# A change to a kernel

A Trainium2 kernel in raw Bass. Each change is traced through the code before it is run; then its result is given, and at the end why.

## The kernel

This version passes the check below.

~~~python
from contextlib import ExitStack
import numpy as np
import concourse.bass as bass
from concourse import mybir
F32 = mybir.dt.float32
BF16 = mybir.dt.bfloat16
ALU = mybir.AluOpType
ACT = mybir.ActivationFunctionType
AX = mybir.AxisListType
BN_EPS = 1e-5
OFFSET = 2.0 ** -18
PEDESTAL = OFFSET ** 2
BETA_BOUND = (1e-6 + PEDESTAL) ** 0.5
GAMMA_BOUND = PEDESTAL ** 0.5
SLOTS = 3
QUARTERS = 4
UP_LEFT, UP, UP_RIGHT, LEFT = range(4)
TAPS = 4
TAP_ROW = {UP_LEFT: 0, UP: 0, UP_RIGHT: 0, LEFT: 1}
TAP_FROM = {UP_LEFT: (0, -1), UP: (0, 0), UP_RIGHT: (1, 0), LEFT: (0, -1)}
TAP_TO = {UP_LEFT: (1, 0), UP: (0, 0), UP_RIGHT: (0, -1), LEFT: (1, 0)}
ACT_TAPS = ((UP,), (UP,), ())
PE_TAPS = ((), (), (UP, LEFT))
TAPS_UNIT = 3
FETCHES = (((0, 0), (0, 1), (0, 2)), ((1, 0), (1, 1), (1, 2)), ((2, 0), (2, 1), (2, 2), (3, 0)), ((3, 1), (3, 2)))
FETCH_FROM = 2
def conv_gdn(nc, x, par, biasrow, out, widths):
    B, C, H, W = out.shape
    QR = H // QUARTERS
    CD = C // SLOTS
    P = C + CD
    ROWS = QR + 1
    UR = 8
    UNITS = QR // UR
    N = UR * W
    BANK = 512
    G = P // TAPS
    BIAS_PARTS = 3
    CUT = QR // 2
    PIECES = [(h, s) for h in range(2) for s in range(SLOTS)]
    UNITS_ALL = B * UNITS
    BLOCKS = UNITS_ALL * SLOTS
    YS, WORKS = 9, 10
    DIAGONALS = [(s, tap) for s in range(SLOTS) for tap in PE_TAPS[s]]
    LOADS = 2 * 16
    LAST_PIECE = len(PIECES) - 1
    POOL_ON_ACT = ((0, "all"), (2, "all"), (4, "all"), (LAST_PIECE, "top"))
    POOL_ON_DVE = ((1, "all"), (3, "all"), (LAST_PIECE, "end"))
    ACT_POOLS = len(POOL_ON_ACT)
    WAKING = 6
    LAST = BLOCKS - SLOTS
    FOURTH = BLOCKS
    HALF = N // 2
    LAST_PARTS = ((LAST, 0, N), (LAST + 1, 0, N), (LAST + 2, 0, HALF), (LAST + 2, HALF, N), (FOURTH, 0, HALF), (FOURTH, HALF, N))
    assert P == 128 and N % BANK == 0
    ctx = ExitStack()
    with ctx:
        def sb(name, shape, dt=F32):
            return ctx.enter_context(nc.sbuf_tensor(name, shape, dt))
        def sem(name):
            return ctx.enter_context(nc.semaphore(name))
        ximg = sb("ximg", [P, 2, SLOTS, ROWS * W])
        y = sb("y", [P, YS, N])
        work = sb("work", [P, WORKS, N])
        sqd = sb("sqd", [C, 2, N])
        pool_out = sb("pool_out", [P, (QR - CUT + 1) * W], BF16)
        part = sb("part", [P, len(PIECES) + 1])
        taps = sb("taps", [P, 2 * SLOTS * TAPS])
        diag = sb("diag", [P, 2, len(DIAGONALS), P])
        ident = sb("ident", [P, P])
        hid = sb("hid", [P, TAPS])
        bnw = sb("bnw", [P, 6])
        own_tap = sb("own_tap", [P, TAPS])
        beta_e = sb("beta_e", [P, SLOTS])
        gam_e = sb("gam_e", [C, C])
        par_s = sb("par_s", [P, par.shape[1]])
        w1r = sb("w1r", [P, SLOTS, TAPS, G])
        bias_f = sb("bias_f", [BIAS_PARTS * 32, 2, SLOTS * P])
        bias_b = sb("bias_b", [BIAS_PARTS * 32, SLOTS * P], BF16)
        bias_p = sb("bias_p", [BIAS_PARTS * 32, SLOTS, P], BF16)
        ones = sb("ones", [BIAS_PARTS * 32, BANK], BF16)
        warm = sb("warm", [P, 1])
        at = 0
        cols = {}
        for name, n in widths:
            cols[name] = par_s[:, at:at + n]
            at += n
        w1_s = cols["w1"].rearrange("p (s r) -> p s r", s=SLOTS)
        w2_s = cols["w2"].rearrange("p (s m) -> p s m", s=SLOTS)
        bias_s, bnp, beta_s, gam_s = cols["bias"], cols["bn"], cols["beta"], cols["gamma"][0:C]
        R = w1_s.shape[2]
        fourth = sqd[:, 1]
        acc = ctx.enter_context(nc.psum_tensor("acc", [P, 2, N], F32))
        den = ctx.enter_context(nc.psum_tensor("den", [P, 2, N], F32))
        par_loaded = sem("par_loaded")
        bias_loaded = sem("bias_loaded")
        x_loaded = [sem(f"x_loaded{i}") for i in range(len(PIECES))]
        warm_set = sem("warm_set")
        warmed = sem("warmed")
        bias_zeroed = sem("bias_zeroed")
        ident_zeroed = sem("ident_zeroed")
        ident_ready = sem("ident_ready")
        own_tap_written = sem("own_tap_written")
        var_ready = sem("var_ready")
        bn_root = sem("bn_root")
        const_step = sem("const_step")
        consts_ready = sem("consts_ready")
        bias_split = sem("bias_split")
        pooled_act = sem("pooled_act")
        pooled_dve = sem("pooled_dve")
        hid_summed = sem("hid_summed")
        hid_normed = sem("hid_normed")
        hid_ready = sem("hid_ready")
        taps_summed = sem("taps_summed")
        taps_ready = sem("taps_ready")
        diag_ready = sem("diag_ready")
        based_act = sem("based_act")
        based_pe = sem("based_pe")
        tap_added = sem("tap_added")
        convolved = sem("convolved")
        squared = sem("squared")
        squared_pool = sem("squared_pool")
        d_moved = [sem(f"d_moved{i}") for i in range(2)]
        fourth_moved = sem("fourth_moved")
        summed = sem("summed")
        normed = sem("normed")
        scaled = sem("scaled")
        scaled_dve = sem("scaled_dve")
        stored = [sem(f"stored{i}") for i in range(WORKS)]
        def place(n):
            t, s = divmod(n, SLOTS)
            b, u = divmod(t, UNITS)
            return b, u, s
        def act_taps(n):
            return (UP,) if n < SLOTS or n >= LAST else ACT_TAPS[n % SLOTS]
        def pe_taps(n):
            return () if n < SLOTS or n >= LAST else PE_TAPS[n % SLOTS]
        def dve_taps(n):
            return [tap for tap in (UP_LEFT, LEFT, UP_RIGHT) if tap not in pe_taps(n)]
        def based(n):
            return sum(bool(act_taps(k)) for k in range(n + 1))
        def based_on_pe(n):
            return sum(bool(pe_taps(k)) for k in range(n + 1))
        def dve_adds(n):
            return sum(len(dve_taps(k)) - 1 for k in range(n + 1))
        def sums_pools(t):
            return t % UNITS < TAPS_UNIT and t // UNITS < B - 1
        def on_pool(n):
            t, s = divmod(n, SLOTS)
            return n < LAST and (s == 0 or s == 1 and sums_pools(t))
        def squares(n):
            return sum(on_pool(k) == on_pool(n) for k in range(n + 1))
        def sums(n):
            return acc[:, n % 2]
        def d_count(t):
            return (t // 2 + 1) * 16 * SLOTS
        def img(b):
            return ximg[:, b % 2]
        def in_rows(ap):
            return ap.rearrange("p (r c) -> p r c", c=W)
        def tap_in(n, tap):
            b, u, s = place(n)
            at = (TAP_ROW[tap] + u * UR) * W
            lo, hi = TAP_FROM[tap]
            return in_rows(img(b)[:, s, at:at + N])[:, :, lo:W + hi]
        def tap_to(ap, tap):
            lo, hi = TAP_TO[tap]
            return in_rows(ap)[:, :, lo:W + hi]
        def tap_w(b, s, tap):
            at = ((b % 2) * SLOTS + s) * TAPS + tap
            return taps[:, at:at + 1]
        def result(n):
            return y[:, n % YS]
        def held(n):
            return work[:, n % WORKS]
        def last_result(n):
            return fourth if n == FOURTH else result(n)[0:C]
        def last_den(n):
            return sums(LAST + 1)[0:C] if n == FOURTH else den[0:C, n % 2]
        def hid_in(n):
            return den[:, n % 2, 0:1]
        def taps_in(n):
            return den[:, n % 2, BANK:BANK + SLOTS * TAPS]
        def piece_rows(h):
            return (0, CUT) if h == 0 else (CUT, ROWS)
        def at(t, s):
            return t * SLOTS + s
        def hid_place(t):
            return at(t - 1, 0)
        def load_rows(sp, b, s, top, end):
            i = PIECES.index((int(top >= CUT), s))
            rows = x[b, s, P * W * top:P * W * end].rearrange("(p f) -> p f", p=P)
            sp.dma_start(img(b)[:, s, top * W:end * W], rows).then_inc(x_loaded[i], 16)
        def load_piece(sp, b, i):
            h, s = PIECES[i]
            r0, r1 = piece_rows(h)
            load_rows(sp, b, s, r0, r0 + UR)
            load_rows(sp, b, s, r0 + UR, r1)
        def load_second(sp, i):
            if i >= SLOTS:
                sp.wait_ge(convolved, 2 * (i - SLOTS) + 2)
            sp.wait_ge(x_loaded[i], LOADS)
            load_piece(sp, 1, i)
        def load_next(sp, b, u, s):
            last_user = (b * UNITS + u) * SLOTS + s
            sp.wait_ge(convolved, 2 * last_user + 2)
            sp.wait_ge(x_loaded[PIECES.index((u // 2, s))], LOADS * (b + 2))
            load_rows(sp, b + 2, s, u * UR, (u + 1) * UR if u < UNITS - 1 else ROWS)
        def fetches(t):
            b, k = divmod(t - FETCH_FROM, UNITS)
            return [(b, u, s) for u, s in FETCHES[k]] if 0 <= b < B - 2 else []
        def store(sp, n):
            if not 0 <= n < LAST:
                return
            b, u, s = place(n)
            sp.wait_ge(scaled, n + 1)
            r = s * QR + u * UR
            sp.dma_start(out[b, :, r:r + UR, :].rearrange("c r w -> c (r w)"), held(n)[0:C]).then_inc(stored[n % WORKS], 16)
            r = SLOTS * QR + u * UR
            sp.dma_start(out[b, s * CD:(s + 1) * CD, r:r + UR, :].rearrange("c r w -> c (r w)"),
                         held(n)[C:P]).then_inc(stored[n % WORKS], 16)
        def move_fourth(sp, n):
            s = n - LAST
            sp.wait_ge(convolved, 2 * n + 2)
            sp.wait_ge(summed, LAST - SLOTS)
            sp.dma_start(fourth[s * CD:(s + 1) * CD], result(n)[C:P]).then_inc(fourth_moved, 16)
        def store_last(sp, k):
            n, lo, hi = LAST_PARTS[k]
            r = (n - LAST) * QR + (UNITS - 1) * UR
            sp.wait_ge(scaled_dve, k + 1)
            sp.dma_start(out[B - 1, :, r + lo // W:r + hi // W, :].rearrange("c r w -> c (r w)"),
                         held(n)[0:C, lo:hi]).then_inc(stored[n % WORKS], 16)
        def stores(n):
            return 2 if n < LAST else sum(n == m for m, _, _ in LAST_PARTS)
        def wait_stored(engine, n):
            if n >= WORKS:
                engine.wait_ge(stored[n % WORKS], 32 * (n // WORKS))
        def wait_squared(engine, n):
            engine.wait_ge(squared_pool if on_pool(n) else squared, squares(n))
        def first_rows(i, part_of):
            r0, r1 = piece_rows(PIECES[i][0])
            r0, mid = max(r0, 1), (r0 + r1) // 2
            return {"all": (r0, r1), "top": (r0, mid), "end": (mid, r1)}[part_of]
        def pool_on_act(act, b, i, part_of, k):
            r0, r1 = first_rows(i, part_of)
            act.wait_ge(x_loaded[i], LOADS * (b + 1))
            if k > 0:
                act.wait_ge(pooled_act, k)
            src = img(b)[:, PIECES[i][1], r0 * W:r1 * W]
            nc.scalar.activation(pool_out[:, 0:(r1 - r0) * W], src, ACT.Copy,
                                 accum_out=part[:, i:i + 1]).then_inc(pooled_act, 1)
        def pool_next(act, t, k):
            b, u = divmod(t, UNITS)
            if b < B - 1 and u < TAPS_UNIT:
                i = 2 * u + k
                pool_on_act(act, b + 1, i, "all", ACT_POOLS + b * len(PIECES) + 2 * u + (1 - k))
        def pools_done(b):
            return ACT_POOLS + b * len(PIECES)
        def hidden(act, b, n):
            act.wait_ge(hid_summed, b + 1)
            nc.scalar.activation(bnw[:, 5:6], hid_in(n), ACT.Identity, bias=bnw[:, 1:2], scale=bnw[:, 0:1]).then_inc(hid_normed, 1)
            act.wait_ge(hid_normed, b + 1)
            nc.scalar.activation(hid[:, :], own_tap[:, :], ACT.Relu, scale=bnw[:, 5:6]).then_inc(hid_ready, 1)
        def read_taps(act, b, n):
            act.wait_ge(taps_summed, b + 1)
            half = SLOTS * TAPS
            nc.scalar.copy(taps[:, (b % 2) * half:(b % 2 + 1) * half], taps_in(n)).then_inc(taps_ready, 1)
            act.wait_ge(taps_ready, b + 1)
        def diagonals(act, b):
            for k, (s, tap) in enumerate(DIAGONALS):
                nc.scalar.activation(diag[:, b % 2, k], ident[:, :], ACT.Copy, scale=tap_w(b, s, tap)).then_inc(diag_ready, 1)
        def base_on_act(act, n):
            if n >= BLOCKS or not act_taps(n):
                return
            b, u, s = place(n)
            if n >= 2:
                act.wait_ge(convolved, 2 * (n - 2) + 2)
            nc.scalar.activation(in_rows(sums(n)), tap_in(n, UP), ACT.Identity,
                                 bias=bias_s[:, s:s + 1], scale=tap_w(b, s, UP)).then_inc(based_act, 1)
        def square(act, n):
            if not 0 <= n < LAST or on_pool(n):
                return
            act.wait_ge(convolved, 2 * n + 2)
            wait_stored(act, n)
            nc.scalar.activation(held(n), result(n), ACT.Square).then_inc(squared, 1)
        def move_d(act, n):
            if not 0 <= n < LAST:
                return
            t, s = divmod(n, SLOTS)
            wait_squared(act, n)
            if t >= 2:
                act.wait_ge(summed, (t - 2) * SLOTS + SLOTS)
            act.dma_start(sqd[s * CD:(s + 1) * CD, t % 2], held(n)[C:P]).then_inc(d_moved[t % 2], 16)
        def square_last(act, k):
            n, lo, hi = LAST_PARTS[k]
            if n == FOURTH:
                act.wait_ge(fourth_moved, 16 * SLOTS)
            else:
                act.wait_ge(convolved, 2 * n + 2)
            wait_stored(act, n)
            nc.scalar.activation(held(n)[0:C, lo:hi], last_result(n)[:, lo:hi], ACT.Square).then_inc(squared, 1)
        def rsqrt(act, n):
            if not 0 <= n < LAST:
                return
            act.wait_ge(summed, n + 1)
            s = n % SLOTS
            nc.scalar.activation(held(n), den[:, n % 2], ACT.Abs_reciprocal_sqrt, bias=beta_e[:, s:s + 1]).then_inc(normed, 1)
        def rsqrt_last(act, k):
            n, lo, hi = LAST_PARTS[k]
            act.wait_ge(summed, LAST + k + 1)
            nc.scalar.activation(held(n)[0:C, lo:hi], last_den(n)[:, lo:hi], ACT.Abs_reciprocal_sqrt,
                                 bias=beta_e[0:C, 0:1]).then_inc(normed, 1)
        def hidden_sum(n, s, col, first, last):
            return nc.tensor.matmul(hid_in(n), w1r[:, s].rearrange("p t g -> p (t g)"), col, start=first, stop=last)
        def keep_awake(n):
            for _ in range(WAKING):
                nc.tensor.matmul(den[:, n % 2, 0:BANK], bias_p[:, 0], ones[:, :], start=True, stop=True)
        def first_hidden_sums(pe):
            end = len(PIECES)
            order = ((0, pooled_act, 1), (2, pooled_act, 2), (1, pooled_dve, 1), (4, pooled_act, 3),
                     (3, pooled_dve, 2), (LAST_PIECE, pooled_act, 4), (end, pooled_dve, 3))
            for k, (i, pooled, count) in enumerate(order):
                pe.wait_ge(pooled, count)
                ins = hidden_sum(1, PIECES[min(i, LAST_PIECE)][1], part[:, i:i + 1], k == 0, k == len(order) - 1)
                if k == 2:
                    keep_awake(0)
            ins.then_inc(hid_summed, 1)
        def hidden_sums(pe, b, n):
            pe.wait_ge(pooled_act, pools_done(b))
            pe.wait_ge(normed, n - 1)
            for i, (_, s) in enumerate(PIECES):
                ins = hidden_sum(n, s, part[:, i:i + 1], i == 0, i == LAST_PIECE)
            ins.then_inc(hid_summed, 1)
        def tap_sums(pe, b, n):
            pe.wait_ge(hid_ready, b + 1)
            for s in range(SLOTS):
                ins = nc.tensor.matmul(taps_in(n)[:, s * TAPS:(s + 1) * TAPS], w2_s[:, s], hid[:, :], start=True, stop=True)
            ins.then_inc(taps_summed, 1)
        def base_on_pe(pe, n):
            if n >= BLOCKS or not pe_taps(n):
                return
            b, u, s = place(n)
            added = list(pe_taps(n))
            pe.wait_ge(diag_ready, (b + 1) * len(DIAGONALS))
            if act_taps(n):
                pe.wait_ge(based_act, based(n))
            elif n >= 2:
                pe.wait_ge(convolved, 2 * (n - 2) + 2)
            rows = BANK // W
            for j in range(N // BANK):
                dst = sums(n)[:, j * BANK:(j + 1) * BANK]
                if not act_taps(n):
                    nc.tensor.matmul(dst, bias_p[:, s], ones[:, :], start=True, stop=False)
                for tap in added:
                    ins = nc.tensor.matmul(tap_to(dst, tap), diag[:, b % 2, DIAGONALS.index((s, tap))],
                                           tap_in(n, tap)[:, j * rows:(j + 1) * rows], start=False, stop=tap == added[-1])
            ins.then_inc(based_pe, 1)
        def denominators(pe, n):
            if not 0 <= n < LAST:
                return
            t, s = divmod(n, SLOTS)
            wait_squared(pe, n)
            pe.wait_ge(d_moved[t % 2], d_count(t))
            if n >= 2:
                pe.wait_ge(normed, n - 1)
            if n == 1:
                pe.wait_ge(taps_ready, 1)
            for j in range(0, N, BANK):
                for g in range(SLOTS):
                    own = slice(g * CD, (g + 1) * CD)
                    nc.tensor.matmul(den[own, n % 2, j:j + BANK], gam_e[:, own], held(n)[0:C, j:j + BANK], start=True, stop=True)
                ins = nc.tensor.matmul(den[C:P, n % 2, j:j + BANK], gam_e[:, s * CD:(s + 1) * CD],
                                       sqd[:, t % 2, j:j + BANK], start=True, stop=True)
            ins.then_inc(summed, 1)
        def denominators_last(pe, k):
            n, lo, hi = LAST_PARTS[k]
            pe.wait_ge(squared, squares(LAST - 1) + k + 1)
            if n == FOURTH:
                pe.wait_ge(convolved, 2 * (LAST + 1) + 2)
            elif lo == 0:
                pe.wait_ge(normed, n - 1)
            for j in range(lo, hi, BANK):
                ins = nc.tensor.matmul(last_den(n)[:, j:j + BANK], gam_e[:, :], held(n)[0:C, j:j + BANK], start=True, stop=True)
            ins.then_inc(summed, 1)
        def pool_on_dve(dve, i, part_of):
            r0, r1 = first_rows(i, part_of)
            col = len(PIECES) if part_of == "end" else i
            dve.wait_ge(x_loaded[i], LOADS)
            nc.vector.reduce_sum(part[:, col:col + 1], img(0)[:, PIECES[i][1], r0 * W:r1 * W], AX.X).then_inc(pooled_dve, 1)
        def add_tap(n, tap, src, dst):
            b, u, s = place(n)
            return nc.vector.scalar_tensor_tensor(out=tap_to(dst, tap), in0=tap_in(n, tap), scalar=tap_w(b, s, tap),
                                                  in1=tap_to(src, tap), op0=ALU.mult, op1=ALU.add)
        def conv(dve, n):
            b, u, s = place(n)
            *first, last = dve_taps(n)
            if pe_taps(n):
                dve.wait_ge(based_pe, based_on_pe(n))
            else:
                dve.wait_ge(based_act, based(n))
            if (u, s) == (0, 0):
                dve.wait_ge(taps_ready, b + 1)
            for k, tap in enumerate(first):
                add_tap(n, tap, sums(n), sums(n)).then_inc(tap_added, 1)
                dve.wait_ge(tap_added, dve_adds(n) - len(first) + k + 1)
            if n >= YS:
                dve.wait_ge(scaled, n - YS + 1)
            add_tap(n, last, sums(n), result(n)).then_inc(convolved, 1)
            edge = slice(W - 1, W) if last == UP_RIGHT else slice(0, 1)
            nc.vector.tensor_copy(in_rows(result(n))[:, :, edge], in_rows(sums(n))[:, :, edge]).then_inc(convolved, 1)
        def scale_last(dve, k):
            n, lo, hi = LAST_PARTS[k]
            dve.wait_ge(normed, LAST + k + 1)
            part_of = held(n)[0:C, lo:hi]
            nc.vector.tensor_tensor(part_of, last_result(n)[:, lo:hi], part_of, ALU.mult).then_inc(scaled_dve, 1)
        def square_on_pool(pool, n):
            if not 0 <= n < LAST or not on_pool(n):
                return
            pool.wait_ge(convolved, 2 * n + 2)
            wait_stored(pool, n)
            nc.gpsimd.tensor_tensor(held(n), result(n), result(n), ALU.mult).then_inc(squared_pool, 1)
        def scale(pool, n):
            if not 0 <= n < LAST:
                return
            pool.wait_ge(normed, n + 1)
            nc.gpsimd.tensor_tensor(held(n), result(n), held(n), ALU.mult).then_inc(scaled, 1)
        block = ctx.enter_context(nc.Block())
        @block.sync
        def _(sp):
            for i in range(len(PIECES)):
                load_piece(sp, 0, i)
            for i in range(len(PIECES)):
                load_second(sp, i)
            for t in range(UNITS_ALL - 1):
                for b, u, s in fetches(t):
                    load_next(sp, b, u, s)
                store(sp, at(t - 2, 1))
                store(sp, at(t - 2, 2))
                store(sp, at(t - 1, 0))
            store(sp, LAST - 5)
            move_fourth(sp, LAST)
            store(sp, LAST - 4)
            move_fourth(sp, LAST + 1)
            move_fourth(sp, LAST + 2)
            for n in range(LAST - 3, LAST):
                store(sp, n)
            for k in range(len(LAST_PARTS)):
                store_last(sp, k)
            for k in range(WORKS):
                sp.wait_ge(stored[k], 16 * sum(stores(n) for n in range(k, FOURTH + 1, WORKS)))
        @block.scalar
        def _(act):
            act.dma_start(par_s[:, :], par[:, :]).then_inc(par_loaded, 16)
            act.wait_ge(bias_zeroed, 1)
            for i in range(BIAS_PARTS):
                act.dma_start(bias_f[32 * i:32 * i + 1, 0], biasrow[:, :]).then_inc(bias_loaded, 16)
            act.wait_ge(warm_set, 1)
            nc.scalar.activation(warm[:, :], warm[:, :], ACT.Abs_reciprocal_sqrt).then_inc(warmed, 1)
            act.wait_ge(var_ready, 1)
            nc.scalar.activation(bnw[:, 3:4], bnw[:, 2:3], ACT.Abs_reciprocal_sqrt).then_inc(bn_root, 1)
            for k, (i, part_of) in enumerate(POOL_ON_ACT):
                pool_on_act(act, 0, i, part_of, k)
            act.wait_ge(own_tap_written, TAPS + 1)
            act.wait_ge(consts_ready, 1)
            hidden(act, 0, 1)
            act.wait_ge(ident_ready, 1)
            read_taps(act, 0, 1)
            base_on_act(act, 0)
            base_on_act(act, 1)
            diagonals(act, 0)
            base_on_act(act, 2)
            for t in range(UNITS_ALL - 1):
                b, u = divmod(t, UNITS)
                chain = u == TAPS_UNIT and b < B - 1
                move_d(act, at(t - 1, 2))
                rsqrt(act, at(t - 2, 2))
                pool_next(act, t, 1)
                if chain:
                    hidden(act, b + 1, hid_place(t))
                square(act, at(t, 1))
                pool_next(act, t, 0)
                if chain:
                    read_taps(act, b + 1, hid_place(t))
                    diagonals(act, b + 1)
                base_on_act(act, at(t + 1, 0))
                rsqrt(act, at(t - 1, 0))
                move_d(act, at(t, 0))
                square(act, at(t, 2))
                rsqrt(act, at(t - 1, 1))
                move_d(act, at(t, 1))
                if t == UNITS_ALL - 2:
                    move_d(act, LAST - 1)
                base_on_act(act, at(t + 1, 1))
            rsqrt(act, LAST - SLOTS - 1)
            base_on_act(act, LAST + 2)
            square_last(act, 0)
            rsqrt(act, LAST - 3)
            square_last(act, 1)
            rsqrt(act, LAST - 2)
            rsqrt(act, LAST - 1)
            square_last(act, 2)
            square_last(act, 3)
            rsqrt_last(act, 0)
            rsqrt_last(act, 1)
            square_last(act, 4)
            square_last(act, 5)
            for k in range(2, len(LAST_PARTS)):
                rsqrt_last(act, k)
        @block.tensor
        def _(pe):
            pe.wait_ge(consts_ready, 1)
            pe.wait_ge(bias_split, 1)
            first_hidden_sums(pe)
            tap_sums(pe, 0, 1)
            for t in range(UNITS_ALL):
                b, u = divmod(t, UNITS)
                chain = u == TAPS_UNIT and b < B - 1
                for s in range(SLOTS):
                    denominators(pe, at(t - 2, s))
                if chain:
                    hidden_sums(pe, b + 1, hid_place(t))
                base_on_pe(pe, at(t, 2))
                if chain:
                    tap_sums(pe, b + 1, hid_place(t))
                    pe.wait_ge(taps_ready, b + 2)
            pe.wait_ge(normed, LAST - SLOTS - 1)
            keep_awake(LAST - SLOTS)
            for n in range(LAST - SLOTS, LAST):
                denominators(pe, n)
            for k in range(len(LAST_PARTS)):
                denominators_last(pe, k)
        @block.vector
        def _(dve):
            nc.vector.memset(warm[:, :], 1.0).then_inc(warm_set, 1)
            nc.vector.memset(w1r[:, :], 0.0)
            nc.vector.memset(ones[:, :], 1.0)
            nc.vector.memset(bias_f[:, :], 0.0).then_inc(bias_zeroed, 1)
            dve.wait_ge(par_loaded, 16)
            nc.vector.tensor_scalar(bnw[:, 2:3], bnp[:, 3:4], BN_EPS, None, ALU.add).then_inc(var_ready, 1)
            step = [0]
            def chained(ins):
                step[0] += 1
                ins.then_inc(const_step, 1)
                dve.wait_ge(const_step, step[0])
            chained(nc.vector.tensor_scalar(gam_s, gam_s, GAMMA_BOUND, None, ALU.max))
            chained(nc.vector.tensor_tensor(gam_e[:, :], gam_s, gam_s, ALU.mult))
            chained(nc.vector.tensor_scalar(gam_e[:, :], gam_e[:, :], PEDESTAL, None, ALU.subtract))
            chained(nc.vector.tensor_scalar(beta_s, beta_s, BETA_BOUND, None, ALU.max))
            chained(nc.vector.tensor_tensor(beta_e[:, :], beta_s, beta_s, ALU.mult))
            chained(nc.vector.tensor_scalar(beta_e[:, :], beta_e[:, :], PEDESTAL, None, ALU.subtract))
            for t in range(TAPS):
                chained(nc.vector.tensor_copy(w1r[:, :, t, 0:R], w1_s))
            dve.wait_ge(bn_root, 1)
            v, r, q = bnw[:, 2:3], bnw[:, 3:4], bnw[:, 4:5]
            for _ in range(2):
                chained(nc.vector.tensor_tensor(q, r, r, ALU.mult))
                chained(nc.vector.tensor_tensor(q, q, v, ALU.mult))
                chained(nc.vector.tensor_scalar(q, q, -0.5, 1.5, ALU.mult, ALU.add))
                chained(nc.vector.tensor_tensor(r, r, q, ALU.mult))
            chained(nc.vector.tensor_tensor(r, r, bnp[:, 0:1], ALU.mult))
            chained(nc.vector.tensor_tensor(q, r, bnp[:, 2:3], ALU.mult))
            chained(nc.vector.tensor_tensor(bnw[:, 1:2], bnp[:, 1:2], q, ALU.subtract))
            nc.vector.tensor_scalar(bnw[:, 0:1], r, 1.0 / (H * W), None, ALU.mult).then_inc(consts_ready, 1)
            dve.wait_ge(bias_loaded, 16 * BIAS_PARTS)
            b_at, rest, part_b = bias_f[:, 0], bias_f[:, 1], bias_b[:, :]
            for i in range(BIAS_PARTS):
                chained(nc.vector.tensor_copy(part_b, b_at))
                row = slice(32 * i, 32 * i + 32)
                ins = nc.vector.tensor_copy(bias_p[row].rearrange("p s m -> p (s m)"), bias_b[row])
                if i < BIAS_PARTS - 1:
                    chained(ins)
                    chained(nc.vector.tensor_tensor(rest, b_at, part_b, ALU.subtract))
                    chained(nc.vector.tensor_copy(b_at, rest))
            ins.then_inc(bias_split, 1)
            for i, part_of in POOL_ON_DVE:
                pool_on_dve(dve, i, part_of)
            for n in range(BLOCKS):
                conv(dve, n)
            for k in range(len(LAST_PARTS)):
                scale_last(dve, k)
        @block.gpsimd
        def _(pool):
            nc.gpsimd.memset(ident[:, :], 0.0).then_inc(ident_zeroed, 1)
            nc.gpsimd.memset(own_tap[:, :], 0.0).then_inc(own_tap_written, 1)
            for t in range(TAPS):
                pool.wait_ge(own_tap_written, t + 1)
                nc.gpsimd.memset(own_tap[t * G:(t + 1) * G, t:t + 1], 1.0).then_inc(own_tap_written, 1)
            pool.wait_ge(own_tap_written, TAPS + 1)
            pool.wait_ge(ident_zeroed, 1)
            nc.gpsimd.affine_select(out=ident[:, :], in_=ident[:, :], compare_op=ALU.not_equal, fill=1.0, base=0,
                                    pattern=[[-1, P]], channel_multiplier=1).then_inc(ident_ready, 1)
            for t in range(-1, UNITS_ALL):
                square_on_pool(pool, at(t + 1, 0))
                scale(pool, at(t - 1, 1))
                square_on_pool(pool, at(t + 1, 1))
                scale(pool, at(t - 1, 2))
                scale(pool, at(t, 0))
def kernel(x, L0_conv_w1, L0_conv_gamma, L0_conv_beta, L0_conv_running_mean, L0_conv_running_var, L0_conv_w2,
           L0_conv_b2, L0_conv_bias, L1_conv_beta, L1_conv_gamma):
    import concourse.bacc as bacc
    from concourse.bass_utils import run_bass_kernel_spmd
    w1t, w2, gammat = np.asarray(L0_conv_w1).T, np.asarray(L0_conv_w2), np.asarray(L1_conv_gamma).T
    C, R = w1t.shape
    CD, G, taps = C // SLOTS, 128 // TAPS, w2.reshape(C, -1, R)
    def by_slots(a):
        return np.stack([np.concatenate([a, a[s * CD:(s + 1) * CD]]) for s in range(SLOTS)], 1)
    w2_rows = np.zeros((TAPS, G, C), np.float32)
    w2_rows[:, :R] = taps[:, :TAPS].transpose(1, 2, 0)
    w2_rows[:, R] = np.asarray(L0_conv_b2).reshape(C, -1)[:, :TAPS].T
    bn = np.zeros((TAPS, G, 4), np.float32)
    for i, a in enumerate((L0_conv_gamma, L0_conv_beta, L0_conv_running_mean, L0_conv_running_var)):
        bn[:, :R, i] = np.asarray(a)
    bn[:, R, 1] = 1.0
    bias = by_slots(np.asarray(L0_conv_bias).reshape(-1, 1))
    fields = {
        "w1": by_slots(w1t).reshape(128, -1),
        "w2": by_slots(w2_rows.reshape(128, C).T).transpose(2, 1, 0).reshape(128, -1),
        "bias": bias.reshape(128, SLOTS),
        "bn": bn.reshape(128, 4),
        "beta": by_slots(np.asarray(L1_conv_beta).reshape(-1, 1)).reshape(128, SLOTS),
        "gamma": np.pad(gammat, ((0, CD), (0, 0))),
    }
    rows = np.pad(np.asarray(x), ((0, 0), (0, 0), (1, 0), (0, 0)))
    B, _, H, W = x.shape
    QR, UR = H // QUARTERS, 8
    slots = [np.concatenate([rows[:, :, s * QR:s * QR + QR + 1], rows[:, s * CD:(s + 1) * CD, SLOTS * QR:]], 1)
             for s in range(SLOTS)]
    chunks = [np.stack([a[:, :, r:r + UR + (r + UR == QR)].reshape(B, -1) for a in slots], 1) for r in range(0, QR, UR)]
    arrays = {
        "x": np.ascontiguousarray(np.concatenate(chunks, 2)),
        "par": np.ascontiguousarray(np.concatenate(list(fields.values()), 1)),
        "biasrow": np.ascontiguousarray(bias.reshape(128, SLOTS).T.reshape(1, -1)),
    }
    nc = bacc.Bacc("TRN2", target_bir_lowering=False, num_devices=1)
    aps = {n: nc.dram_tensor(f"in_{n}", a.shape, F32, kind="ExternalInput").ap() for n, a in arrays.items()}
    out = nc.dram_tensor("out_y", x.shape, F32, kind="ExternalOutput").ap()
    conv_gdn(nc, out=out, widths=[(name, a.shape[1]) for name, a in fields.items()], **aps)
    r = run_bass_kernel_spmd(nc, [{f"in_{n}": a for n, a in arrays.items()}], core_ids=[0])
    return r.results[0]["out_y"]
~~~

## The check

Each version is built for the chip and then run in the instruction-level simulator with its race detector on. The run must end, and the outputs must be finite and agree with the reference within bounds. A version can fail by a data race, a semaphore race, a deadlock, NaN or inf, wrong values, a read of memory that it has not written, or a refusal by the build. The simulator fills memory that was never written with NaN and refuses most reads of bytes that still belong to an earlier tile. The race detector takes semaphore waits and drains, with what follows from them, as order. Queue order serves between TensorE's matmuls and transposes, except in the row-tile case below; on another engine it does not order a compute instruction's write after an earlier compute instruction's read, whatever the distance. It also counts as data races, when nothing orders them, two engines on one PSUM bank and 32-partition quadrant, reads included; two matmuls from different row tiles of one tiling mode into one bank and quadrant; and two Pool instructions in which different Q7 cores both read or both write the same 16 partitions, the cores being counted from each operand's start partition. A wait on an engine's compute instruction covers its earlier compute instructions. Most reads of SBUF or PSUM bytes last written under another tensor's name are refused, padding included.

## Change 1, to the kernel above

~~~diff
--- before.py
+++ after.py
@@ -44,8 +44,8 @@
     DIAGONALS = [(s, tap) for s in range(SLOTS) for tap in PE_TAPS[s]]
     LOADS = 2 * 16
     LAST_PIECE = len(PIECES) - 1
-    POOL_ON_ACT = ((0, "all"), (2, "all"), (4, "all"), (LAST_PIECE, "top"))
-    POOL_ON_DVE = ((1, "all"), (3, "all"), (LAST_PIECE, "end"))
+    POOL_ON_ACT = ((0, "all", 0), (2, "all", 2), (4, "all", 4), (LAST_PIECE, "end", 6))
+    POOL_ON_DVE = ((1, "all", 1), (3, "all", 3), (LAST_PIECE, "top", 5), (LAST_PIECE, "mid", 7))
     ACT_POOLS = len(POOL_ON_ACT)
     WAKING = 6
     LAST = BLOCKS - SLOTS
@@ -64,11 +64,12 @@
         work = sb("work", [P, WORKS, N])
         sqd = sb("sqd", [C, 2, N])
         pool_out = sb("pool_out", [P, (QR - CUT + 1) * W], BF16)
-        part = sb("part", [P, len(PIECES) + 1])
+        part = sb("part", [P, len(PIECES) + 2])
         taps = sb("taps", [P, 2 * SLOTS * TAPS])
         diag = sb("diag", [P, 2, len(DIAGONALS), P])
         ident = sb("ident", [P, P])
         hid = sb("hid", [P, TAPS])
+        begun = sb("begun", [P, 1])
         bnw = sb("bnw", [P, 6])
         own_tap = sb("own_tap", [P, TAPS])
         beta_e = sb("beta_e", [P, SLOTS])
@@ -106,9 +107,15 @@
         const_step = sem("const_step")
         consts_ready = sem("consts_ready")
         bias_split = sem("bias_split")
+        x_top = sem("x_top")
+        sums_begun = sem("sums_begun")
+        first_tap_ready = sem("first_tap_ready")
+        first_tap_summed = sem("first_tap_summed")
+        half_based = sem("half_based")
         pooled_act = sem("pooled_act")
         pooled_dve = sem("pooled_dve")
         hid_summed = sem("hid_summed")
+        hid_begun = sem("hid_begun")
         hid_normed = sem("hid_normed")
         hid_ready = sem("hid_ready")
         taps_summed = sem("taps_summed")
@@ -179,6 +186,10 @@
             return sums(LAST + 1)[0:C] if n == FOURTH else den[0:C, n % 2]
         def hid_in(n):
             return den[:, n % 2, 0:1]
+        def last_hid_in(n):
+            return den[:, (n + 1) % 2, 0:1]
+        def first_taps_in(n):
+            return den[:, (n + 1) % 2, BANK:BANK + TAPS]
         def taps_in(n):
             return den[:, n % 2, BANK:BANK + SLOTS * TAPS]
         def piece_rows(h):
@@ -187,10 +198,13 @@
             return t * SLOTS + s
         def hid_place(t):
             return at(t - 1, 0)
+        def loaded(i, b):
+            return LOADS * (b + 1) - (LOADS // 2 if i == LAST_PIECE else 0)
         def load_rows(sp, b, s, top, end):
             i = PIECES.index((int(top >= CUT), s))
+            landed = x_top if (b, i, top) == (0, LAST_PIECE, CUT) else x_loaded[i]
             rows = x[b, s, P * W * top:P * W * end].rearrange("(p f) -> p f", p=P)
-            sp.dma_start(img(b)[:, s, top * W:end * W], rows).then_inc(x_loaded[i], 16)
+            sp.dma_start(img(b)[:, s, top * W:end * W], rows).then_inc(landed, 16)
         def load_piece(sp, b, i):
             h, s = PIECES[i]
             r0, r1 = piece_rows(h)
@@ -199,12 +213,13 @@
         def load_second(sp, i):
             if i >= SLOTS:
                 sp.wait_ge(convolved, 2 * (i - SLOTS) + 2)
-            sp.wait_ge(x_loaded[i], LOADS)
+            sp.wait_ge(x_loaded[i], loaded(i, 0))
             load_piece(sp, 1, i)
         def load_next(sp, b, u, s):
             last_user = (b * UNITS + u) * SLOTS + s
             sp.wait_ge(convolved, 2 * last_user + 2)
-            sp.wait_ge(x_loaded[PIECES.index((u // 2, s))], LOADS * (b + 2))
+            i = PIECES.index((u // 2, s))
+            sp.wait_ge(x_loaded[i], loaded(i, b + 1))
             load_rows(sp, b + 2, s, u * UR, (u + 1) * UR if u < UNITS - 1 else ROWS)
         def fetches(t):
             b, k = divmod(t - FETCH_FROM, UNITS)
@@ -239,21 +254,21 @@
             engine.wait_ge(squared_pool if on_pool(n) else squared, squares(n))
         def first_rows(i, part_of):
             r0, r1 = piece_rows(PIECES[i][0])
-            r0, mid = max(r0, 1), (r0 + r1) // 2
-            return {"all": (r0, r1), "top": (r0, mid), "end": (mid, r1)}[part_of]
-        def pool_on_act(act, b, i, part_of, k):
+            mid, end = r0 + UR, r1 - UR // 2
+            return {"all": (max(r0, 1), r1), "top": (r0, mid), "mid": (mid, end), "end": (end, r1)}[part_of]
+        def pool_on_act(act, b, i, part_of, col, k):
             r0, r1 = first_rows(i, part_of)
-            act.wait_ge(x_loaded[i], LOADS * (b + 1))
+            act.wait_ge(x_loaded[i], loaded(i, b))
             if k > 0:
                 act.wait_ge(pooled_act, k)
             src = img(b)[:, PIECES[i][1], r0 * W:r1 * W]
             nc.scalar.activation(pool_out[:, 0:(r1 - r0) * W], src, ACT.Copy,
-                                 accum_out=part[:, i:i + 1]).then_inc(pooled_act, 1)
+                                 accum_out=part[:, col:col + 1]).then_inc(pooled_act, 1)
         def pool_next(act, t, k):
             b, u = divmod(t, UNITS)
             if b < B - 1 and u < TAPS_UNIT:
                 i = 2 * u + k
-                pool_on_act(act, b + 1, i, "all", ACT_POOLS + b * len(PIECES) + 2 * u + (1 - k))
+                pool_on_act(act, b + 1, i, "all", i, ACT_POOLS + b * len(PIECES) + 2 * u + (1 - k))
         def pools_done(b):
             return ACT_POOLS + b * len(PIECES)
         def hidden(act, b, n):
@@ -266,6 +281,14 @@
             half = SLOTS * TAPS
             nc.scalar.copy(taps[:, (b % 2) * half:(b % 2 + 1) * half], taps_in(n)).then_inc(taps_ready, 1)
             act.wait_ge(taps_ready, b + 1)
+        def read_other_taps(act):
+            act.wait_ge(taps_summed, 1)
+            nc.scalar.copy(taps[:, TAPS:SLOTS * TAPS], taps_in(1)[:, TAPS:SLOTS * TAPS]).then_inc(taps_ready, 1)
+            act.wait_ge(taps_ready, 1)
+        def first_base_on_act(act):
+            act.wait_ge(first_tap_ready, 1)
+            nc.scalar.activation(sums(0)[:, 0:HALF], img(0)[:, 0, 0:HALF], ACT.Identity,
+                                 bias=bias_s[:, 0:1], scale=tap_w(0, 0, UP)).then_inc(based_act, 1)
         def diagonals(act, b):
             for k, (s, tap) in enumerate(DIAGONALS):
                 nc.scalar.activation(diag[:, b % 2, k], ident[:, :], ACT.Copy, scale=tap_w(b, s, tap)).then_inc(diag_ready, 1)
@@ -310,26 +333,36 @@
             act.wait_ge(summed, LAST + k + 1)
             nc.scalar.activation(held(n)[0:C, lo:hi], last_den(n)[:, lo:hi], ACT.Abs_reciprocal_sqrt,
                                  bias=beta_e[0:C, 0:1]).then_inc(normed, 1)
-        def hidden_sum(n, s, col, first, last):
-            return nc.tensor.matmul(hid_in(n), w1r[:, s].rearrange("p t g -> p (t g)"), col, start=first, stop=last)
+        def hidden_sum(to, s, col, first, last):
+            return nc.tensor.matmul(to, w1r[:, s].rearrange("p t g -> p (t g)"), col, start=first, stop=last)
         def keep_awake(n):
             for _ in range(WAKING):
                 nc.tensor.matmul(den[:, n % 2, 0:BANK], bias_p[:, 0], ones[:, :], start=True, stop=True)
         def first_hidden_sums(pe):
-            end = len(PIECES)
-            order = ((0, pooled_act, 1), (2, pooled_act, 2), (1, pooled_dve, 1), (4, pooled_act, 3),
-                     (3, pooled_dve, 2), (LAST_PIECE, pooled_act, 4), (end, pooled_dve, 3))
-            for k, (i, pooled, count) in enumerate(order):
+            rest = ((0, pooled_act, 1), (2, pooled_act, 2), (1, pooled_dve, 1), (3, pooled_dve, 2), (4, pooled_act, 3),
+                    (LAST_PIECE, pooled_dve, 3))
+            for k, (i, pooled, count) in enumerate(rest):
                 pe.wait_ge(pooled, count)
-                ins = hidden_sum(1, PIECES[min(i, LAST_PIECE)][1], part[:, i:i + 1], k == 0, k == len(order) - 1)
+                ins = hidden_sum(hid_in(1), PIECES[i][1], part[:, i:i + 1], k == 0, k == len(rest) - 1)
                 if k == 2:
                     keep_awake(0)
-            ins.then_inc(hid_summed, 1)
+            ins.then_inc(sums_begun, 1)
+            s = PIECES[LAST_PIECE][1]
+            pe.wait_ge(pooled_act, ACT_POOLS)
+            hidden_sum(last_hid_in(1), s, part[:, 6:7], True, False)
+            pe.wait_ge(pooled_dve, len(POOL_ON_DVE))
+            hidden_sum(last_hid_in(1), s, part[:, 7:8], False, True).then_inc(hid_summed, 1)
+        def first_tap_sums(pe):
+            pe.wait_ge(hid_ready, 1)
+            nc.tensor.matmul(first_taps_in(1), w2_s[:, 0], hid[:, :], start=True, stop=True).then_inc(first_tap_summed, 1)
+            for s in range(1, SLOTS):
+                ins = nc.tensor.matmul(taps_in(1)[:, s * TAPS:(s + 1) * TAPS], w2_s[:, s], hid[:, :], start=True, stop=True)
+            ins.then_inc(taps_summed, 1)
         def hidden_sums(pe, b, n):
             pe.wait_ge(pooled_act, pools_done(b))
             pe.wait_ge(normed, n - 1)
             for i, (_, s) in enumerate(PIECES):
-                ins = hidden_sum(n, s, part[:, i:i + 1], i == 0, i == LAST_PIECE)
+                ins = hidden_sum(hid_in(n), s, part[:, i:i + 1], i == 0, i == LAST_PIECE)
             ins.then_inc(hid_summed, 1)
         def tap_sums(pe, b, n):
             pe.wait_ge(hid_ready, b + 1)
@@ -382,11 +415,32 @@
             for j in range(lo, hi, BANK):
                 ins = nc.tensor.matmul(last_den(n)[:, j:j + BANK], gam_e[:, :], held(n)[0:C, j:j + BANK], start=True, stop=True)
             ins.then_inc(summed, 1)
-        def pool_on_dve(dve, i, part_of):
+        def pool_on_dve(dve, i, part_of, col):
             r0, r1 = first_rows(i, part_of)
-            col = len(PIECES) if part_of == "end" else i
-            dve.wait_ge(x_loaded[i], LOADS)
+            if part_of == "top":
+                dve.wait_ge(x_top, 16)
+            else:
+                dve.wait_ge(x_loaded[i], loaded(i, 0))
             nc.vector.reduce_sum(part[:, col:col + 1], img(0)[:, PIECES[i][1], r0 * W:r1 * W], AX.X).then_inc(pooled_dve, 1)
+        def begin_first_hidden(dve):
+            dve.wait_ge(consts_ready, 1)
+            dve.wait_ge(sums_begun, 1)
+            nc.vector.tensor_scalar(begun[:, :], hid_in(1), bnw[:, 0:1], bnw[:, 1:2], ALU.mult, ALU.add).then_inc(hid_begun, 1)
+        def first_hidden(dve):
+            dve.wait_ge(hid_summed, 1)
+            dve.wait_ge(hid_begun, 1)
+            nc.vector.scalar_tensor_tensor(out=bnw[:, 5:6], in0=last_hid_in(1), scalar=bnw[:, 0:1], in1=begun[:, :],
+                                           op0=ALU.mult, op1=ALU.add).then_inc(hid_normed, 1)
+            dve.wait_ge(own_tap_written, TAPS + 1)
+            dve.wait_ge(hid_normed, 1)
+            nc.vector.tensor_scalar(hid[:, :], own_tap[:, :], bnw[:, 5:6], 0.0, ALU.mult, ALU.max).then_inc(hid_ready, 1)
+        def first_base(dve):
+            dve.wait_ge(first_tap_summed, 1)
+            nc.vector.tensor_copy(taps[:, 0:TAPS], first_taps_in(1)).then_inc(first_tap_ready, 1)
+            dve.wait_ge(first_tap_ready, 1)
+            low = slice(HALF, N)
+            nc.vector.tensor_scalar(sums(0)[:, low], img(0)[:, 0, 0:N][:, low], tap_w(0, 0, UP), bias_s[:, 0:1],
+                                    ALU.mult, ALU.add).then_inc(half_based, 1)
         def add_tap(n, tap, src, dst):
             b, u, s = place(n)
             return nc.vector.scalar_tensor_tensor(out=tap_to(dst, tap), in0=tap_in(n, tap), scalar=tap_w(b, s, tap),
@@ -398,7 +452,9 @@
                 dve.wait_ge(based_pe, based_on_pe(n))
             else:
                 dve.wait_ge(based_act, based(n))
-            if (u, s) == (0, 0):
+            if n == 0:
+                dve.wait_ge(half_based, 1)
+            if n == 1 or b > 0 and (u, s) == (0, 0):
                 dve.wait_ge(taps_ready, b + 1)
             for k, tap in enumerate(first):
                 add_tap(n, tap, sums(n), sums(n)).then_inc(tap_added, 1)
@@ -458,14 +514,13 @@
             nc.scalar.activation(warm[:, :], warm[:, :], ACT.Abs_reciprocal_sqrt).then_inc(warmed, 1)
             act.wait_ge(var_ready, 1)
             nc.scalar.activation(bnw[:, 3:4], bnw[:, 2:3], ACT.Abs_reciprocal_sqrt).then_inc(bn_root, 1)
-            for k, (i, part_of) in enumerate(POOL_ON_ACT):
-                pool_on_act(act, 0, i, part_of, k)
+            for k, (i, part_of, col) in enumerate(POOL_ON_ACT):
+                pool_on_act(act, 0, i, part_of, col, k)
             act.wait_ge(own_tap_written, TAPS + 1)
             act.wait_ge(consts_ready, 1)
-            hidden(act, 0, 1)
             act.wait_ge(ident_ready, 1)
-            read_taps(act, 0, 1)
-            base_on_act(act, 0)
+            first_base_on_act(act)
+            read_other_taps(act)
             base_on_act(act, 1)
             diagonals(act, 0)
             base_on_act(act, 2)
@@ -511,7 +566,7 @@
             pe.wait_ge(consts_ready, 1)
             pe.wait_ge(bias_split, 1)
             first_hidden_sums(pe)
-            tap_sums(pe, 0, 1)
+            first_tap_sums(pe)
             for t in range(UNITS_ALL):
                 b, u = divmod(t, UNITS)
                 chain = u == TAPS_UNIT and b < B - 1
@@ -572,8 +627,12 @@
                     chained(nc.vector.tensor_tensor(rest, b_at, part_b, ALU.subtract))
                     chained(nc.vector.tensor_copy(b_at, rest))
             ins.then_inc(bias_split, 1)
-            for i, part_of in POOL_ON_DVE:
-                pool_on_dve(dve, i, part_of)
+            for i, part_of, col in POOL_ON_DVE:
+                if part_of == "mid":
+                    begin_first_hidden(dve)
+                pool_on_dve(dve, i, part_of, col)
+            first_hidden(dve)
+            first_base(dve)
             for n in range(BLOCKS):
                 conv(dve, n)
             for k in range(len(LAST_PARTS)):
~~~

### Trace

1. Hunks in order.
- Pool lists gain a column; piece 5 splits into "top" (DVE, col 5), "mid" (DVE, col 7), "end" (ACT, col 6).
- `part` gets 8 columns; new `begun`; six new semaphores.
- `last_hid_in(1)` = `den[:,0,0:1]`, `first_taps_in(1)` = `den[:,0,512:516]`.
- `loaded`, `load_rows`: the first DMA of piece 5, image 0, signals `x_top`; `load_second`, `load_next` use `loaded`.
- `first_rows`, `pool_on_act`, `pool_next`: new ranges, column.
- `read_other_taps`, `first_base_on_act` (writes `sums(0)[:, 0:HALF]`).
- `first_hidden_sums` in two groups; `first_tap_sums`.
- DVE: `begin_first_hidden`, `first_hidden`, `first_base` (writes `sums(0)[:, HALF:N]`); `conv` waits.
- Engine blocks call these; `hidden(act,0,1)`, `read_taps(act,0,1)`, `base_on_act(act,0)` go.

2. Shapes. H, W are not printed. `TAPS_UNIT = 3` and four `FETCHES` entries give UNITS = 4, QR = 32, CUT = 16, ROWS = 33, H = 128. `acc` and `den` are each [P,2,N] fp32 and share 16 KiB per partition: 16·N ≤ 16384, N ≤ 1024. `taps_in` reaches `BANK:BANK+12`, so N > 512, and `N % BANK == 0` gives N = 1024, W = 128, HALF = 512. Banks: acc[0] two (A0, A1), acc[1] two, den[0] D00, D01, den[1] D10, D11.

3. Load counts, piece 5. Image 0: rows 16–24 go to `x_top`, rows 24–33 to `x_loaded[5]` = 16 = `loaded(5,0)`. `load_second` waits 16, adds 32: 48 = `loaded(5,1)` = 64−16. `load_next(b=0,u=2,s=2)` waits `loaded(5,1)` = 48, adds 16; (3,2) waits 48, adds 16: 80 = `loaded(5,2)`. Every count is the old one less 16. Can image 1's increments meet a wait for 16? SP issues them only after its own wait for 16 and `convolved >= 6`, and DVE's convs follow its "mid" wait and `hid_summed`, which follows ACT's "end" pool. The other pieces keep their counts.

4. Row cover. Piece 5: r0 = 16, r1 = 33, mid = 24, end = 29. "top" 16–24 is exactly the `x_top` DMA; "mid" 24–29 and "end" 29–33 lie in the second DMA, waited at 16. The three are disjoint and cover 17 rows. "all" is unchanged. Later readers of rows 16–24 of slot 2: DVE waited `x_top` itself; PE's `base_on_pe` waits `diag_ready` from ACT, which follows `taps_summed`, which follows `pooled_dve >= 4`. The image 2 load over those rows follows `convolved`.

5. `part`. `pooled_dve` counts 1, 2, 3, 4 for columns 1, 3, 5, 7; `pooled_act` 1..4 for 0, 2, 4, 6. `rest` waits (3, dve, 2), (4, act, 3), (5, dve, 3); column 6 waits act 4, column 7 waits dve 4. All match, and columns 5, 6, 7 use slot 2. Image 1's pools overwrite columns 0–5 on ACT after `read_other_taps` waited `taps_summed`, later on PE than those reads. `ACT_POOLS` stays 4.

6. PSUM groups. The `hid_in(1)` group lives in D10, `start` at k = 0, `stop` at k = 5. `keep_awake(0)` writes D00 with `start=True`, another bank. The second group starts in D00 afterwards with `True`, overwrites column 0, and the second matmul adds. The Trainium skill, PSUM — Partial Sum Buffer, states that matmuls start and complete in program order, so the warm-up writes land first. `bias_p` has 96 rows, which spans more than 64, and it already preceded 128-row matmuls into D00 (`denominators` 0).

7. Bank collisions at start-up. The same page states that two engines on one bank and quadrant collide, reads included, other banks being clean.
- DVE reads D10 (`begin_first_hidden`) after `sums_begun`; PE meanwhile writes D00 only.
- DVE reads D00 after `hid_summed`; PE's next matmul waits `hid_ready`, incremented by a later DVE instruction.
- PE writes D01 (`first_tap_summed`), DVE reads it after that wait; PE meanwhile writes `taps_in(1)[:,4:12]` in D11.
- ACT reads D11 after `taps_summed`; DVE is on D01, A1 or A0.
- ACT writes A0 (columns 0–511), DVE writes A1 (512–1023). With HALF = BANK these are distinct banks.
- `conv(0)` touches both after `based_act >= 1` and `half_based >= 1`.

8. Later PE writes to `den`. `denominators(0)` overwrites D00, D01 after `squared_pool >= 1`, which follows `convolved >= 2`, a DVE instruction later than both reads. `denominators(1)` overwrites D10, D11 after `taps_ready >= 1` (ACT's read) and `squared`, following `convolved >= 4` (DVE's read of D10).

9. Values and operands. `begun` = scale·S1 + shift; `bnw[:,5]` = scale·S2 + `begun` = scale·(S1+S2) + shift, as before. `hid` = max(`own_tap`·v, 0) is the old Relu. Each DVE instruction has at most one PSUM tensor input, PSUM writes are fp32, both pointer scalars are fp32, all SBUF operands start at partition 0. `begun` is written before `hid_begun`, `bnw[:,0:2]` before `consts_ready`, `own_tap` before count 5. The base is the UP tap: `tap_in(0,UP)` is `img(0)[:,0,0:N]` uncut, so both halves equal w·x + bias. Piece 0 was waited by ACT in its first pool; DVE has it through `sums_begun`, after `pooled_act >= 1`.

10. `taps`. Columns 0–3 are written by DVE; ACT and DVE both wait `first_tap_ready`. Columns 4–11 are written by ACT, which waits `taps_ready` before `base_on_act(1)` and `diagonals`. `conv(0)` reads slot 0 only; `conv(1)` waits `taps_ready >= 1`, and `conv(2)` follows that wait. Image 2's overwrite of these columns follows `square`'s `convolved` waits on ACT.

11. Semaphores with a changed producer. `hid_normed`, `hid_ready`: DVE gives 1, ACT gives 2 for image 1. Could ACT's increment meet DVE's or PE's wait for 1? ACT's comes at t = 3, after `first_tap_ready`, which follows both waits. `hid_summed`, `taps_summed`, `taps_ready`, `based_act` keep one increment for image 0, so `based(n)` holds. ACT's overwrite of `bnw[:,5]` follows `first_tap_ready`, later on DVE than the read; its overwrite of `hid` follows `hid_summed >= 2`, later on PE than the tap matmuls.

12. Deadlock. DVE: pools 1, 3, "top", then `sums_begun`. PE needs `pooled_dve` 3 and `pooled_act` 3, neither waiting on PE. Then "mid", `hid_summed`, `hid_ready`, `first_tap_summed`, `first_tap_ready`, ACT's half, `taps_summed`. The chain has no cycle. The removed ACT blocks took waits on `hid_summed`, `hid_normed` and `taps_summed`; the last returns in `read_other_taps` and covers the first two.

13. DVE neighbours. "mid" after `begin_first_hidden` shares no bytes. `first_hidden` reads after waits. `first_base` rereads `taps` after its wait. `conv(0)` rereads A1 after `half_based`.

14. Weighing. No fault was found in counts, banks, values or order. The riskiest new access is ACT and DVE writing `sums(0)` together; `low = slice(HALF, N)` with HALF = 512 keeps them on separate banks, and `dve.wait_ge(half_based, 1)` with the `based_act` wait orders `conv(0)`. The forecast is a pass.

Verdict before the run: it passes the check (chance of passing: 85 in 100).

### Result

The version passed the check. It also gave the right result on a Trainium2 chip.

## Why change 1 passed

A near version failed with a data race:

~~~text
PsumBankConflict: PSUM bank conflict (core 0): DVE READ(den) and the earlier PE WRITE(den) both use PSUM bank 6, partitions 0-31, and nothing orders them: the earlier instruction is PE instruction #13 and engine DVE is only synchronized with PE instructions through #12.
Prior Instruction I-833 :  PE Matmult wait:S[pooled_act]>=4 out=[dt.float32@den_set+1025:[[2048, 128], [1, 1]]] in=[dt.float32@part_set+6:[[8, 128], [1, 1]], dt.float32@w1r_set+256:[[384, 128], [1, 128]]] start_tensor_calc=True stop_tensor_calc=False tile_size=(128, 128) tile_position=(0, 0) 
[cut]
~~~

From that version to this one:

~~~diff
--- before.py
+++ after.py
@@ -188,7 +188,7 @@
             return den[:, n % 2, 0:1]
         def last_hid_in(n):
-            return den[:, n % 2, 1:2]
+            return den[:, (n + 1) % 2, 0:1]
         def first_taps_in(n):
-            return den[:, n % 2, TAPS:2 * TAPS]
+            return den[:, (n + 1) % 2, BANK:BANK + TAPS]
         def taps_in(n):
             return den[:, n % 2, BANK:BANK + SLOTS * TAPS]
~~~

The tightest place is `begin_first_hidden`. DVE reads `hid_in(1)` = `den[:, 1, 0:1]` after waiting on PE only through `sums_begun`, while PE goes on to the two `last_hid_in(1)` matmuls, and nothing orders the first of them against that read. It holds because `return den[:, (n + 1) % 2, 0:1]` sends them to `den[:, 0]`, another bank.

The rule comes from the Trainium skill, PSUM — Partial Sum Buffer: two engines on one bank and quadrant collide even at different addresses, and different banks run clean. The message agrees.

The near version had `den[:, n % 2, 1:2]`, column 1 beside column 0. I-833 writes `den_set+1025` (1024 + 1), reads `part_set+6`, waits `pooled_act >= 4` and starts a group, so it is `hidden_sum(last_hid_in(1), s, part[:, 6:7], True, False)`. Six sums and six `keep_awake` matmuls make #12 the one that increments `sums_begun`; I-833 is #13. The DVE read is cut from the message, but every other DVE read of `den` follows `hid_summed`, which is on #14. A read synchronized only through #12 is therefore the `tensor_scalar` of `begin_first_hidden`.

Before the change ACT read `hid_in(1)` only after `hid_summed`, on the group's last matmul. The message says nothing of `first_taps_in`; moving either line alone is not run.

The trace in hindsight. Step 7 decided it: "DVE reads D10 … PE meanwhile writes D00 only" is the pair that the near version broke. Step 14 ranked the `sums(0)` halves riskier.

Step 6 is false in "128-row matmuls into D00 (`denominators` 0)": these contract over C = 96 rows. It also closed on the passing code; the pass shows no row-tile race reported.

Step 8 is false in "and `squared`": `on_pool(1)` is true for B > 1, so `denominators(1)` waits `squared_pool >= 2`, which still follows `convolved >= 4`.

Step 11 is false in its wording on `based_act`: that semaphore gets one increment for each block that ACT bases, not one for image 0. Block 0 keeps its one, so `based(n)` does hold.

Step 2 inferred unprinted shapes; the message's row of 2048 confirms N = 1024.

To carry over. When a change lets one engine read a matmul result from PSUM on an early semaphore while TensorE continues, work out the bank of every matmul issued after that increment and before TensorE next waits on the reader. A neighbouring column in the same bank and quadrant collides.
